# A change to a kernel

A Trainium2 kernel in raw Bass. Each change is traced through the code before it is run; then its result is given, and at the end why.

## The inputs

The reference program's inputs, by name, type and shape:

~~~text
x: float32 [32, 64, 128]
ctx_1024: float32 [32, 64, 128]
L0_xattn_w_q: float32 [128, 128]
L0_xattn_w_k: float32 [128, 128]
L0_xattn_w_v: float32 [128, 128]
L0_ffn_shared_w1: float32 [512, 128]
L0_ffn_shared_w2: float32 [128, 512]
L0_ffn_experts_w1: float32 [8, 512, 128]
L0_ffn_experts_w2: float32 [8, 128, 512]
L0_ffn_gate_w: float32 [8, 128]
~~~

## The kernel

This version passes the check below. Parts that the changes do not touch are left out, as marked.

~~~python
from contextlib import ExitStack
import concourse.bass as bass
from concourse import mybir
P = 128
F32 = mybir.dt.float32
I32 = mybir.dt.int32
U32 = mybir.dt.uint32
BF16 = mybir.dt.bfloat16
ALU = mybir.AluOpType
ACT = mybir.ActivationFunctionType
AX_X = mybir.AxisListType.X
EPS = 1e-5
MASKED = -1.0e35
TAKEN = -3.0e38
RSQRT_MAGIC = float(0x5F3759DF)
THIRDS = ((0, 3), (3, 6), (6, 8))
HIGH_AHEAD = 3
ROW = 132
NOWHERE = 1 << 20
EARLY = 12
PEELED = 5
U = 3
def expert_blocks(tokens, experts):
    return 2 * tokens // P + experts - 1
def build(nc, acts, w_small, w1_cols, w2_cols, out_rows, routed, picked):
    QUADS, _, _, QW = acts.shape
    QT = QW // P
    TILES = QUADS * QT
    D = P
    T = TILES * P
    NE = w1_cols.shape[1] - 1
    HID = w1_cols.shape[2]
    HC = HID // P
    S = 64
    GT = 8
    GROUPS = TILES // GT
    QG = GT // QT
    SCALE = 1.0 / D ** 0.5
    REGION = T + P
    BLOCKS = expert_blocks(T, NE)
    SPARE = BLOCKS - 2 * T // P
    TURNS = BLOCKS // U
    assert BLOCKS == TURNS * U
    with ExitStack() as ctx:
        def sb(name, shape, dt=F32):
            return ctx.enter_context(nc.sbuf_tensor(name, shape, dt))
        def sem(name):
            return ctx.enter_context(nc.semaphore(name))
        acts_sb = sb("acts_sb", [P, QUADS, 3, QW])
        def x_cols_of(q):
            return acts_sb[:, q, 0, :]
        def x_tile(i):
            return acts_sb[:, i // QT, 1, (i % QT) * D:(i % QT + 1) * D]
        def c_cols(at, n):
            return acts_sb[:, at // QW, 2, at % QW:at % QW + n]
        W_EARLY, W_ALL = 2 * D, w_small.shape[1]
        EXT = D + NE + 1
# ... lines 58 to 69 left out
        before = sb("before", [P, P], BF16)
        rank_key = sb("rank_key", [P, GT, NE])
        region_start = sb("region_start", [P, GT, NE])
        block_no = sb("block_no", [1, BLOCKS])
        ones8 = sb("ones8", [1, NE])
        empty_row = sb("empty_row", [P, ROW])
        wq_c = sb("wq_c", [P, D])
        qk_w = sb("qk_w", [P, D])
        tT = sb("tT", [P, T])
# ... lines 79 to 95 left out
        sent = sb("sent", [P, TILES, 2, ROW])
        x2nT = sb("x2nT", [P, T])
        gw_c = sb("gw_c", [P, NE])
        first = sb("first", [P, GT, NE])
# ... lines 100 to 119 left out
        ends = sb("ends", [1, NE])
        real = sb("real", [1, BLOCKS])
        passed = sb("passed", [1, BLOCKS, NE])
        passed2 = sb("passed2", [1, BLOCKS, NE])
        of_f = sb("of_f", [1, BLOCKS])
        row_f = sb("row_f", [1, BLOCKS])
        block_expert = sb("block_expert", [1, BLOCKS], I32)
        block_row = sb("block_row", [1, BLOCKS], I32)
        tail_row = sb("tail_row", [1, NE], I32)
        rows_needed = sb("rows_needed", [1, BLOCKS], I32)
        low_landed = sb("low_landed", [1, U], I32)
        is_low = sb("is_low", [1, BLOCKS])
        low_turns = sb("low_turns", [1, U])
        mark_only = sb("mark_only", [1, 1])
        table_loaded = sb("table_loaded", [1, 1])
        dm = sb("dm", [P, TILES])
        low_side = sb("low_side", [P, GT])
        half_turn = sb("half_turn", [P, TILES])
        h_sb = sb("h_sb", [P, 2, HC, QW])
        acc = sb("acc", [P, TILES, D])
        xg = sb("xg", [P, U, ROW])
        xgT = sb("xgT", [P, U, P])
        w1_blk = sb("w1_blk", [P, U, HID])
        hT = sb("hT", [P, U, HID])
        y_sb = sb("y_sb", [P, U, D])
        y_early = sb("y_early", [P, PEELED * U, D])
        goes_to = sb("goes_to", [P, BLOCKS], U32)
        row_gate = sb("row_gate", [P, BLOCKS])
        def y_quad(k, q):
            return acts_sb[:, q, 2 * k, :].rearrange("p (i d) -> p i d", d=D)
        def y_tile(k, i):
            return acts_sb[:, i // QT, 2 * k, (i % QT) * D:(i % QT + 1) * D]
        def ps(name, shape):
            return ctx.enter_context(nc.psum_tensor(name, shape, F32))
        banks = [ps(f"bank{i}", [P, 512]) for i in range(4)]
        wide_ps = ps("wide_ps", [P, 3, 512])
        banks.append(ps("bank7", [P, 512]))
        def o_tile(i, c0, c1):
            return wide_ps[:, i // 3, (i % 3) * EXT + c0:(i % 3) * EXT + c1]
        def o_part(j0, j1, n, c0, c1):
            return wide_ps[:, j0:j1, 0:n * EXT].rearrange("p j (i e) -> p j i e", e=EXT)[:, :, :, c0:c1]
# ... lines 161 to 166 left out
        ps_yb = tuple(wide_ps[:, k, :] for k in range(3))
        RANKS = TILES * NE
# ... lines 169 to 177 left out
        route_consts = sem("route_consts")
# ... lines 179 to 211 left out
        placed = sem("placed")
        sent_low = sem("sent_low")
        sent_high = sem("sent_high")
        rows_ready = sem("rows_ready")
        count_psum = sem("count_psum")
        tails_known = sem("tails_known")
        blocks_known = sem("blocks_known")
        tails_done = sem("tails_done")
        dm_done = sem("dm_done")
        h_psum = sem("h_psum")
        h_sbuf = sem("h_sbuf")
        y_psum = sem("y_psum")
        acc_done = sem("acc_done")
# ... lines 225 to 229 left out
        hT_done = sem("hT_done")
        yb_psum = sem("yb_psum")
        yb_ready = sem("yb_ready")
        yb_sent = [sem(f"yb_sent{u}") for u in range(U)]
        early_sent = sem("early_sent")
        ld_y = [[sem(f"ld_y{k}_{q}") for q in range(QUADS)] for k in range(2)]
        high_added = sem("high_added")
        half_turn_done = sem("half_turn_done")
        stored = sem("stored")
        dve_step = sem("dve_step")
        pool_step = sem("pool_step")
        def all_turns(eng, body, peeled=1):
            for turn in range(peeled):
                for u in range(U):
                    body(turn * U + u, turn, u)
            with eng.Fori(peeled, TURNS - 1) as turn:
                for u in range(U):
                    body(turn * U + u, turn, u)
            for u in range(U):
                body((TURNS - 1) * U + u, TURNS - 1, u)
        block = ctx.enter_context(nc.Block())
        @block.sync
        def _(sp):
            sp.dma_start(w_sb[:, 0:W_EARLY], w_small[:, 0:W_EARLY]).then_inc(ld_w, 16)
            tiles = [slice(q * QT, (q + 1) * QT) for q in range(QUADS)]
            for g in range(GROUPS):
                quads = range(g * QG, (g + 1) * QG)
                for q in quads:
                    sp.dma_start(acts_sb[:, q, 0:2, :], acts[q, :, 0:2, :]).then_inc(ld_x[q], 16)
                    if q == 0:
                        sp.dma_start(w_sb[:, W_EARLY:W_ALL], w_small[:, W_EARLY:W_ALL]).then_inc(ld_w2, 16)
                for q in quads:
                    sp.dma_start(acts_sb[:, q, 2, :], acts[q, :, 2, :]).then_inc(ld_cT[q], 16)
            sp.dma_start(w1_sb[:, NE, :], w1_cols[:, NE, :]).then_inc(ld_shared, 16)
            sp.dma_start(w2_sb[:, NE, :, :], w2_cols[:, NE, :, :]).then_inc(ld_shared, 16)
            sp.wait_ge(route_consts, 1)
            for k in range(SPARE):
                r = k * P
                sp.dma_start(routed[r:r + P, :], empty_row[:]).then_inc(tails_done, 16)
            sp.dma_start(w1_sb[:, 0:NE, :], w1_cols[:, 0:NE, :]).then_inc(ld_experts, 16)
            sp.dma_start(w2_sb[:, 0:NE, :, :], w2_cols[:, 0:NE, :, :]).then_inc(ld_experts, 16)
            sp.wait_ge(tails_known, 1)
            for e in range(NE):
                r = sp.value_load(tail_row[0:1, e:e + 1], min_val=0, max_val=SPARE * P + NE * REGION - P)
                sp.dma_start(routed[bass.ds(r, P), :], empty_row[:]).then_inc(tails_done, 16)
            sp.wait_ge(blocks_known, 1)
            def look_up(b):
                r = sp.value_load(block_row[0:1, bass.ds(b, 1)], min_val=0, max_val=SPARE * P + NE * REGION - P)
                if isinstance(b, int) and b < EARLY:
                    return r, sp.value_load(rows_needed[0:1, b:b + 1], min_val=1, max_val=3)
                return r, None
            ahead = [look_up(b) for b in range(2)]
            sp.wait_ge(tails_done, 16 * (SPARE + NE))
            def load_block(b, turn, u):
                first = isinstance(turn, int) and turn == 0
                r, needed = ahead[b] if first and u < 2 else look_up(b)
                if needed is not None:
                    sp.wait_ge(rows_ready, needed)
                elif isinstance(b, int) and b == EARLY:
                    sp.wait_ge(rows_ready, 3)
                if not first:
                    sp.wait_ge(w1_ready, b - U + 1)
                sp.dma_start(xg[:, u, :], routed[bass.ds(r, P), :]).then_inc(ld_blk[u], 16)
            all_turns(sp, load_block, peeled=EARLY // U + 1)
            sp.wait_ge(early_sent, 16 * PEELED * U)
            landed = [sp.value_load(low_landed[0:1, u:u + 1], min_val=16, max_val=16 * (TURNS - PEELED))
                      for u in range(U)]
            for u in range(U):
                sp.wait_ge(yb_sent[u], landed[u])
            for q in range(QUADS):
                sp.dma_start(y_quad(0, q),
                             picked[q * QW:(q + 1) * QW, :].rearrange("(i p) d -> p i d", p=P)).then_inc(ld_y[0][q], 16)
            for u in range(U):
                sp.wait_ge(yb_sent[u], 16 * (TURNS - PEELED))
            for q in range(QUADS):
                sp.dma_start(y_quad(1, q),
                             picked[T + q * QW:T + (q + 1) * QW, :].rearrange("(i p) d -> p i d", p=P)
                             ).then_inc(ld_y[1][q], 16)
            for q in range(QUADS):
                sp.wait_ge(high_added, q + 1)
                sp.dma_start(out_rows[:, tiles[q], :], acc[:, tiles[q], :]).then_inc(stored, 16)
            sp.wait_ge(stored, 16 * QUADS)
        @block.gpsimd
        def _(pool):
            steps = [0]
            def link(ins):
                steps[0] += 1
                ins.then_inc(pool_step, 1)
                pool.wait_ge(pool_step, steps[0])
            G = nc.gpsimd
            link(G.memset(ident[:], 0.0))
            G.affine_select(out=ident[:], in_=ident[:], compare_op=ALU.not_equal, fill=1.0, base=0,
                            pattern=[[-1, P]], channel_multiplier=1).then_inc(ident_done, 1)
            pool.wait_ge(ident_done, 1)
            link(G.memset(ident_b[:], 0.0))
            link(G.affine_select(out=ident_b[:], in_=ident_b[:], compare_op=ALU.not_equal, fill=1.0, base=0,
# ... lines 326 to 335 left out
            G.memset(v_sb[:, :, EXT - 1], 1.0).then_inc(consts_done, 1)
            pool.wait_ge(consts_done, 1)
            link(G.iota(rank_key[:], pattern=[[0, GT], [-1, NE]], base=NE, channel_multiplier=0,
                        allow_small_or_imprecise_dtypes=True))
# ... lines 340 to 344 left out
            link(G.memset(ones_b[:], 1.0))
            link(G.affine_select(out=before[:], in_=ones_b[:], compare_op=ALU.is_gt, fill=0.0, base=0,
                                 pattern=[[1, P]], channel_multiplier=-1))
            link(G.memset(empty_row[:], 0.0))
            link(G.iota(empty_row[:, D:D + 1].bitcast(I32), pattern=[[0, 1]], base=NOWHERE, channel_multiplier=0))
            link(G.memset(sent[:, :, :, D + 2:ROW], 0.0))
            G.iota(sent[:, :, :, D].bitcast(I32), pattern=[[P, TILES], [T, 2]], base=0,
                   channel_multiplier=1).then_inc(route_consts, 1)
            G.memset(mark_only[:], 0.0).then_inc(rows_ready, 1)
            pool.wait_ge(rows_ready, 1)
            pool.wait_ge(route_consts, 1)
            def inverse_root(dst, var):
                link(G.tensor_scalar(var_eps[:], var, EPS, None, ALU.add))
                return G.tensor_tensor(dst, var_eps[:], minus_half[:], ALU.pow)
            for g in range(GROUPS):
                tiles = slice(g * GT, (g + 1) * GT)
                pool.wait_ge(var1_known, g + 1)
                inverse_root(rstd1[:, tiles], mv1[:, tiles, 1]).then_inc(norm1_known, 1)
                pool.wait_ge(norm1_known, g + 1)
            tiles = slice(0, GT)
            pool.wait_ge(var2_known, 1)
            link(inverse_root(rstd2[:, tiles], mv2[:, tiles, 1]))
            link(G.tensor_tensor(shift2[:, tiles], mv2[:, tiles, 0], rstd2[:, tiles], ALU.mult))
            G.tensor_scalar(shift2[:, tiles], shift2[:, tiles], -1.0, None, ALU.mult).then_inc(norm2_known[0], 1)
            def send(i, k):
                g = i // GT
                pool.wait_ge(placed, g + 1)
                if k:
                    pool.wait_ge(copied, g + 1)
                else:
                    pool.wait_ge(x2n_done, i + 1)
                G.indirect_dma_start(routed, bass.IndirectOffsetOnAxis(place[:, i, k:k + 1].bitcast(U32), 0),
                                     sent[:, i, k, :], None).then_inc(sent_high if k else sent_low, 16)
            for i in range(GT):
                send(i, 0)
            for i in range(HIGH_AHEAD):
                send(i, 1)
            for i in range(GT, TILES):
                send(i, 0)
            for i in range(HIGH_AHEAD, TILES):
                send(i, 1)
                if i == 2 * HIGH_AHEAD - 1:
                    pool.wait_ge(sent_low, 16 * TILES)
                    G.memset(mark_only[:], 0.0).then_inc(rows_ready, 1)
                    pool.wait_ge(rows_ready, 2)
            pool.wait_ge(sent_high, 16 * TILES)
            G.memset(mark_only[:], 0.0).then_inc(rows_ready, 1)
            pool.wait_ge(rows_ready, 3)
            for b in range(PEELED * U):
                pool.wait_ge(yb_ready, b + 1)
                G.indirect_dma_start(picked, bass.IndirectOffsetOnAxis(goes_to[:, b:b + 1], 0), y_early[:, b, :], None,
                                     bounds_check=2 * T - 1, oob_is_err=False).then_inc(early_sent, 16)
            for b in range(PEELED * U, BLOCKS):
                u = b % U
                pool.wait_ge(yb_ready, b + 1)
                G.indirect_dma_start(picked, bass.IndirectOffsetOnAxis(goes_to[:, b:b + 1], 0), y_sb[:, u, :], None,
                                     bounds_check=2 * T - 1, oob_is_err=False).then_inc(yb_sent[u], 16)
        @block.tensor
        def _(pe):
            mm = nc.tensor.matmul
            def keep_busy(n):
                for _ in range(n):
                    mm(ps_t[1][:, 0:P], ident[:], ident[:], start=True, stop=True)
# ... lines 408 to 411 left out
            def project_t(q):
                pe.wait_ge(ld_x[q], 16)
                if q == 0:
                    pe.wait_ge(qkw_done, 1)
                if q >= 2:
                    pe.wait_ge(t_sbuf, q - 1)
                mm(ps_t[q % 2][:], qk_w[:], x_cols_of(q), start=True, stop=True).then_inc(t_psum, 1)
            def project_v(g, j):
                i0, i1 = (g * GT + i for i in THIRDS[j])
                pe.wait_ge(ld_cT[(i1 - 1) // QT], 16)
                if g == 0 and j == 0:
                    pe.wait_ge(vg_done, 1)
# ... lines 424 to 431 left out
            def weigh_gates():
                pe.wait_ge(consts_done, 1)
                pe.wait_ge(ld_w2, 16)
                pe.wait_ge(qkw_done, 1)
                mm(ps_small[:, D:D + NE], centre[:], gw_sb, start=True, stop=True).then_inc(gw_psum, 1)
            def weigh_values():
                pe.wait_ge(gw_done, 1)
                mm(ps_small[:, D + NE:D + 2 * NE], wvT_sb, gw_c[:], start=True, stop=True).then_inc(vg_psum, 1)
# ... lines 440 to 462 left out
            def transpose_probs(g):
# ... lines 464 to 466 left out
                else:
                    pe.wait_ge(t_sbuf, QUADS)
                for q in range(QG):
                    for i in range(QT):
# ... lines 471 to 507 left out
            def count():
                pe.wait_ge(o_read, GROUPS)
                for t in range(TILES):
                    last = mm(ps_count[:, 0:NE], ones_b[:], chosen[:, t, :], start=(t == 0), stop=(t == TILES - 1))
                last.then_inc(count_psum, 1)
# ... lines 513 to 524 left out
            def down(q):
                pe.wait_ge(h_sbuf, HC * (q + 1))
                if q == 2:
                    pe.wait_ge(acc_done, 1)
                elif q == 0:
                    pe.wait_ge(x2_done, 3 * GROUPS)
                    pe.wait_ge(o_read, GROUPS)
                for i in range(QT):
                    for c in range(HC):
                        last = mm(ps_y[q][:, i * D:(i + 1) * D], h_sb[:, q % 2, c, i * P:(i + 1) * P],
                                  w2_sb[:, NE, c, :], start=(c == 0), stop=(c == HC - 1))
                last.then_inc(y_psum, 1)
# ... lines 537 to 574 left out
            up(3, 2, HC)
            def turn_rows(b, turn, u):
                pe.wait_ge(ld_blk[u], 16 * (turn + 1))
                if not (isinstance(b, int) and b == 0):
                    pe.wait_ge(xgT_done, b)
                nc.tensor.transpose(ps_xg[:, 0:P], xg[:, u, 0:D], ident[:]).then_inc(xg_psum, 1)
            def block_up(b, u):
                pe.wait_ge(w1_ready, b + 1)
                for c in range(HC):
                    last = mm(ps_hT[u][:, c * P:(c + 1) * P], w1_blk[:, u, c * P:(c + 1) * P], xgT[:, u, :],
                              start=True, stop=True)
                last.then_inc(hT_psum, 1)
            def block_down(b, turn, u):
                e = pe.value_load(block_expert[0:1, bass.ds(b, 1)], min_val=0, max_val=NE)
                pe.wait_ge(hT_done, b + 1)
                if isinstance(b, int) and b == 0:
                    pe.wait_ge(acc_done, QUADS - 1)
                if not (isinstance(turn, int) and turn == 0):
                    pe.wait_ge(yb_ready, b - U + 1)
                for c in range(HC):
                    last = mm(ps_yb[u][:, 0:D], hT[:, u, c * P:(c + 1) * P],
                              w2_sb[:, bass.ds(e, 1), c, :].rearrange("p a d -> p (a d)"),
                              start=(c == 0), stop=(c == HC - 1))
                last.then_inc(yb_psum, 1)
            pe.wait_ge(blocks_known, 1)
            pe.wait_ge(ld_experts, 32)
            pe.wait_ge(h_sbuf, HC * QUADS)
            turn_rows(0, 0, 0)
            turn_rows(1, 0, 1)
            block_up(0, 0)
            def block(b, turn, u):
                last_turn = isinstance(b, int)
                if not last_turn or b + 2 < BLOCKS:
                    turn_rows(b + 2, turn + (u + 2) // U, (u + 2) % U)
                if not last_turn or b + 1 < BLOCKS:
                    block_up(b + 1, (u + 1) % U)
                block_down(b, turn, u)
            all_turns(pe, block)
            down(QUADS - 1)
        @block.scalar
        def _(act):
            A = nc.scalar.activation
            act.wait_ge(qkw_psum, 1)
            A(qk_w[:], ps_small[:, 0:D], ACT.Copy, scale=SCALE).then_inc(qkw_done, 1)
            def evacuate_t(q):
                act.wait_ge(t_psum, q + 1)
                A(tT[:, q * QW:(q + 1) * QW], ps_t[q % 2][:], ACT.Copy).then_inc(t_sbuf, 1)
            def evacuate_v(g, j):
                n, (i0, i1) = 3 * g + j, THIRDS[j]
                act.wait_ge(v_psum, n + 1)
                A(v_sb[:, g * GT + i0:g * GT + i1, 0:EXT - 1],
                  ps_v[n][:, 0:(i1 - i0) * (EXT - 1)].rearrange("p (i e) -> p i e", e=EXT - 1),
                  ACT.Copy).then_inc(v_sbuf, 1)
# ... lines 628 to 642 left out
            def normalise(g, q):
                act.wait_ge(norm2_known[g], 1)
                for i in range(g * GT + q * QT, g * GT + (q + 1) * QT):
                    A(sent[:, i, 0, 0:D], x2[:, i, :], ACT.Identity, bias=shift2[:, i:i + 1],
                      scale=rstd2[:, i:i + 1]).then_inc(x2n_done, 1)
            def evacuate_x2nT(g, q):
                n = QG * g + q
                act.wait_ge(x2nT_psum, n + 1)
                A(x2nT[:, n * QW:(n + 1) * QW], ps_x2nT[q][:], ACT.Copy).then_inc(x2nT_done, 1)
            def hidden(q, c0, c1):
                for c in range(c0, c1):
                    act.wait_ge(h_psum, HC * q + c + 1)
                    if q >= 2 and c == 0:
                        act.wait_ge(y_psum, q - 1)
                    A(h_sb[:, q % 2, c, :], ps_up[(q * HC + c) % 2][:], ACT.Silu).then_inc(h_sbuf, 1)
            act.wait_ge(gw_psum, 1)
            A(gw_c[:], ps_small[:, D:D + NE], ACT.Copy).then_inc(gw_done, 1)
# ... lines 660 to 675 left out
            def gate_turn(g):
                tiles = slice(g * GT, (g + 1) * GT)
                act.wait_ge(dm_done, g + 1)
                A(half_turn[:, tiles], dm[:, tiles], ACT.Tanh, scale=0.5).then_inc(half_turn_done, 1)
# ... lines 680 to 697 left out
            def block_hidden(b, turn, u):
                act.wait_ge(hT_psum, b + 1)
                A(hT[:, u, :], ps_hT[u][:], ACT.Silu).then_inc(hT_done, 1)
            all_turns(act, block_hidden)
        @block.vector
        def _(dve):
            steps = [0]
            def link(ins):
                steps[0] += 1
                ins.then_inc(dve_step, 1)
                dve.wait_ge(dve_step, steps[0])
            V = nc.vector
# ... lines 710 to 724 left out
            def statistics1(q):
                dve.wait_ge(ld_x[q], 16)
                last = statistics(x_tile, mv1, range(q * QT, (q + 1) * QT))
                if q % QG == QG - 1:
                    last.then_inc(var1_known, 1)
# ... lines 730 to 740 left out
            def residual(g):
                for j, (i0, i1) in enumerate(THIRDS):
                    dve.wait_ge(o_psum, 3 * g + j + 1)
                    link(V.reciprocal(rsum[:, i0:i1], o_part(j, j + 1, i1 - i0, EXT - 1, EXT)[:, 0, :, 0]))
                    for i in range(i0, i1):
# ... lines 746 to 748 left out
            def statistics2(g):
                dve.wait_ge(x2_done, 3 * (g + 1))
                statistics(lambda i: x2[:, i, :], mv2, range(g * GT, (g + 1) * GT)).then_inc(var2_known, 1)
            def norm2(g):
                tiles = slice(g * GT, (g + 1) * GT)
                dve.wait_ge(var2_known, g + 1)
                rsqrt(rstd2[:, tiles], mv2[:, tiles, 1], newton[:], ve[:])
                V.scalar_tensor_tensor(shift2[:, tiles], mv2[:, tiles, 0], -1.0, rstd2[:, tiles], ALU.mult,
                                       ALU.mult).then_inc(norm2_known[g], 1)
            def logits_of(g):
                for j0, j1, n in ((0, 2, 3), (2, 3, 2)):
# ... lines 760 to 764 left out
                last.then_inc(o_read, 1)
                dve.wait_ge(o_read, g + 1)
                dve.wait_ge(xg_known, QUADS)
                x_part = ps_route[:, g * GT * NE:(g + 1) * GT * NE].rearrange("p (i e) -> p i e", e=NE)
                link(V.tensor_tensor(logits[:], logits[:], x_part, ALU.add))
            def wide(a):
                return a.unsqueeze(2).to_broadcast([P, GT, NE])
            def mark(one_hot, values, top, key):
                link(V.tensor_tensor(tmp[:], values, wide(top), ALU.is_equal))
                link(V.tensor_tensor(tmp[:], tmp[:], rank_key[:], ALU.mult))
                link(V.reduce_max(key, tmp[:], AX_X))
                link(V.tensor_tensor(one_hot, tmp[:], wide(key), ALU.is_equal))
            def choose(g):
# ... lines 778 to 782 left out
                mark(second[:], rest[:], m2[:], key2[:])
                V.tensor_tensor(chosen[:, tiles, :], first[:], second[:], ALU.add).then_inc(chosen_done, 1)
                V.tensor_tensor(dm[:, tiles], m2[:], m1[:], ALU.subtract)
                link(V.tensor_tensor(best_is_low[:, tiles], key1[:], key2[:], ALU.is_gt))
            def gate_arguments(g):
                tiles = slice(g * GT, (g + 1) * GT)
                link(V.tensor_scalar(low_side[:], best_is_low[:, tiles], -2.0, 1.0, ALU.mult, ALU.add))
                link(V.tensor_tensor(dm[:, tiles], dm[:, tiles], low_side[:], ALU.mult))
                dve.wait_ge(norm2_known[g], 1)
                V.tensor_tensor(dm[:, tiles], dm[:, tiles], rstd2[:, tiles], ALU.mult).then_inc(dm_done, 1)
            def put_gates(g):
                tiles = slice(g * GT, (g + 1) * GT)
                dve.wait_ge(half_turn_done, g + 1)
                V.tensor_scalar(sent[:, tiles, 0, D + 1], half_turn[:, tiles], 0.5, 0.5, ALU.mult, ALU.add)
                V.tensor_scalar(sent[:, tiles, 1, D + 1], half_turn[:, tiles], -0.5, 0.5, ALU.mult,
                                ALU.add).then_inc(placed, 1)
            def assign(g):
                dve.wait_ge(rank_psum, g + 1)
                ranks = ps_route[:, RANKS:RANKS + GT * NE].rearrange("p (i e) -> p i e", e=NE)
                V.tensor_tensor(rest[:], ranks, region_start[:], ALU.add).then_inc(rank_read, 1)
                dve.wait_ge(rank_read, g + 1)
                tiles = slice(g * GT, (g + 1) * GT)
                link(V.tensor_tensor(tmp[:], chosen[:, tiles, :], rest[:], ALU.mult))
                V.reduce_max(place_high[:], tmp[:], AX_X)
                link(V.reduce_sum(place_sum[:], tmp[:], AX_X))
                V.tensor_copy(place[:, tiles, 1], place_high[:])
                V.tensor_tensor(place[:, tiles, 0], place_sum[:], place_high[:], ALU.subtract)
            def add_results(k, q):
                dve.wait_ge(ld_y[k][q], 16)
                tiles = slice(q * QT, (q + 1) * QT)
                return V.tensor_tensor(acc[:, tiles, :], acc[:, tiles, :], y_quad(k, q), ALU.add)
            def copy_rows(g):
                tiles = slice(g * GT, (g + 1) * GT)
                dve.wait_ge(x2n_done, GT * (g + 1))
                V.tensor_copy(sent[:, tiles, 1, 0:D], sent[:, tiles, 0, 0:D]).then_inc(copied, 1)
            def plan_blocks():
                dve.wait_ge(count_psum, 1)
                counts = ps_count[0:1, 0:NE]
                V.tensor_tensor(tail_row[:], counts, region_start[0:1, 0, :], ALU.add).then_inc(tails_known, 1)
                link(V.tensor_scalar(count_i[:], counts, float(P - 1), None, ALU.add))
                link(V.tensor_scalar(nblk_i[:], count_i[:], P.bit_length() - 1, None, ALU.logical_shift_right))
                link(V.tensor_copy(nblk[:], nblk_i[:]))
                link(V.tensor_tensor_scan(cum[:], ones8[:], nblk[:], 0.0, ALU.mult, ALU.add))
                V.tensor_scalar(spare_rows[:], cum[:, NE - 1:NE], float(P), -float(2 * T), ALU.mult, ALU.add)
                link(V.tensor_scalar(spare_used[:], cum[:, NE - 1:NE], -1.0, float(BLOCKS), ALU.mult, ALU.add))
                link(V.tensor_scalar(ends[:], cum[:], spare_used[0:1, 0:1], None, ALU.add))
                link(V.tensor_scalar(is_low[:], block_no[:], ends[0:1, NE - 2:NE - 1], None, ALU.is_lt))
                link(V.reduce_sum(low_turns[:], is_low[:, PEELED * U:BLOCKS].rearrange("p (t u) -> p u t", u=U), AX_X))
                V.tensor_scalar(low_landed[:], low_turns[:], 16.0, None, ALU.mult)
                link(V.tensor_scalar(skip[:], nblk[:], -float(P), float(REGION), ALU.mult, ALU.add))
                link(V.tensor_tensor(passed[:], block_no[:].unsqueeze(2).to_broadcast([1, BLOCKS, NE]),
                                     ends[:].unsqueeze(1).to_broadcast([1, BLOCKS, NE]), ALU.is_ge))
                V.tensor_scalar(real[:], block_no[:], spare_used[0:1, 0:1], None, ALU.is_ge)
                link(V.reduce_sum(of_f[:], passed[:], AX_X))
                link(V.tensor_tensor(passed2[:], passed[:], skip[:].unsqueeze(1).to_broadcast([1, BLOCKS, NE]), ALU.mult))
                link(V.reduce_sum(row_f[:], passed2[:], AX_X))
                link(V.tensor_scalar(row_f[:], row_f[:], spare_rows[0:1, 0:1], None, ALU.add))
                link(V.tensor_scalar(passed2[:, :, 0], of_f[:], 1.0, 1.0, ALU.min, ALU.add))
                link(V.tensor_tensor(rows_needed[:], passed2[:, :, 0], real[:], ALU.add))
                link(V.tensor_copy(block_expert[:], of_f[:]))
                V.scalar_tensor_tensor(block_row[:], block_no[:], float(P), row_f[:], ALU.mult,
                                       ALU.add).then_inc(blocks_known, 1)
            def add_shared(q):
                dve.wait_ge(y_psum, q + 1)
                tiles = slice(q * QT, (q + 1) * QT)
                V.tensor_tensor(acc[:, tiles, :], ps_y[q].rearrange("p (i d) -> p i d", i=QT), x2[:, tiles, :],
                                ALU.add).then_inc(acc_done, 1)
            V.memset(probs[:], 0.0).then_inc(probs_clear, 1)
            dve.wait_ge(ld_w, 16)
            link(statistics(lambda i: wq_sb, mv1, range(1)))
            V.tensor_scalar(wq_c[:], wq_sb, mv1[:, 0, 0:1], None, ALU.subtract).then_inc(wq_centred, 1)
            dve.wait_ge(wq_centred, 1)
            statistics1(0)
            statistics1(1)
# ... lines 857 to 862 left out
            logits_of(0)
            dve.wait_ge(route_consts, 1)
            choose(0)
            gate_arguments(0)
# ... lines 867 to 876 left out
            put_gates(1)
            plan_blocks()
            copy_rows(1)
            for q in range(QUADS - 1):
                add_shared(q)
            dve.wait_ge(blocks_known, 1)
            dve.wait_ge(ld_experts, 32)
            def expert_of(b):
                return V.value_load(block_expert[0:1, bass.ds(b, 1)], min_val=0, max_val=NE)
            def stage(b, u, e):
                dve.wait_ge(xg_psum, b + 1)
                V.tensor_copy(xgT[:, u, :], ps_xg[:, 0:P]).then_inc(xgT_done, 1)
                V.tensor_copy(w1_blk[:, u, :], w1_sb[:, bass.ds(e, 1), :].rearrange("p a h -> p (a h)"))
                V.tensor_copy(row_gate[:, bass.ds(b, 1)], xg[:, u, D + 1:D + 2])
                V.tensor_copy(goes_to[:, bass.ds(b, 1)], xg[:, u, D:D + 1].bitcast(U32)).then_inc(w1_ready, 1)
            def result(b, turn, u):
                dve.wait_ge(yb_psum, b + 1)
                gate = row_gate[:, bass.ds(b, 1)]
                if isinstance(turn, int) and turn < PEELED:
                    V.tensor_scalar(y_early[:, b, :], ps_yb[u][:, 0:D], gate, None, ALU.mult).then_inc(yb_ready, 1)
                    return
                if not (isinstance(turn, int) and turn == PEELED):
                    dve.wait_ge(yb_sent[u], 16 * (turn - PEELED))
                V.tensor_scalar(y_sb[:, u, :], ps_yb[u][:, 0:D], gate, None, ALU.mult).then_inc(yb_ready, 1)
            stage(0, 0, expert_of(0))
            stage(1, 1, expert_of(1))
            def block(b, turn, u):
                more = not isinstance(b, int) or b + 2 < BLOCKS
                if more:
                    e = expert_of(b + 2)
                if not isinstance(b, int) or b > 0:
                    result(b - 1, turn if u else turn - 1, (u - 1) % U)
                if more:
                    stage(b + 2, (u + 2) % U, e)
            all_turns(dve, block, peeled=PEELED + 1)
            result(BLOCKS - 1, TURNS - 1, U - 1)
            for q in range(QUADS - 1):
                add_results(0, q)
            add_shared(QUADS - 1)
            dve.wait_ge(acc_done, QUADS)
            link(add_results(0, QUADS - 1))
            for q in range(QUADS):
                add_results(1, q).then_inc(high_added, 1)
def kernel(x, ctx_1024, L0_xattn_w_q, L0_xattn_w_k, L0_xattn_w_v, L0_ffn_shared_w1, L0_ffn_shared_w2,
           L0_ffn_experts_w1, L0_ffn_experts_w2, L0_ffn_gate_w):
    import numpy as np
    import concourse.bacc as bacc
    from concourse.bass_utils import run_bass_kernel_spmd
    B, S, D = x.shape
    tiles = B * S // P
    QW = 4 * P
    quads = B * S // QW
    HID = L0_ffn_shared_w1.shape[0]
    NE = L0_ffn_gate_w.shape[0]
    w1 = np.concatenate([np.asarray(L0_ffn_experts_w1), np.asarray(L0_ffn_shared_w1)[None]])
    w2 = np.concatenate([np.asarray(L0_ffn_experts_w2), np.asarray(L0_ffn_shared_w2)[None]])
    laid_out = {
        "acts": np.stack([np.asarray(x).reshape(quads, QW, D).transpose(0, 2, 1),
                          np.asarray(x).reshape(quads, QW // P, P, D).transpose(0, 2, 1, 3).reshape(quads, P, QW),
                          np.asarray(ctx_1024).reshape(quads, QW, D).transpose(0, 2, 1)], axis=2),
        "w_small": np.concatenate([np.asarray(L0_xattn_w_q).T, np.asarray(L0_xattn_w_k).T,
                                   np.asarray(L0_xattn_w_v).T, np.asarray(L0_ffn_gate_w).T,
                                   np.asarray(L0_xattn_w_v)], axis=1),
        "w1_cols": w1.transpose(2, 0, 1),
        "w2_cols": w2.transpose(2, 0, 1).reshape(HID // P, P, NE + 1, D).transpose(1, 2, 0, 3),
    }
    nc = bacc.Bacc("TRN2", target_bir_lowering=False, num_devices=1)
    arrays, args = {}, []
    for name, a in laid_out.items():
        arrays[name] = np.ascontiguousarray(a)
        args.append(nc.dram_tensor(name, a.shape, mybir.dt.from_np(a.dtype), kind="ExternalInput").ap())
    args.append(nc.dram_tensor("out_rows", (P, tiles, D), F32, kind="ExternalOutput").ap())
    spare = expert_blocks(B * S, NE) - 2 * B * S // P
    args.append(nc.dram_tensor("routed", (NE * (B * S + P) + spare * P, ROW), F32, kind="Internal").ap())
    args.append(nc.dram_tensor("picked", (2 * B * S, D), F32, kind="Internal").ap())
    build(nc, *args)
    r = run_bass_kernel_spmd(nc, [arrays], core_ids=[0])
    return np.ascontiguousarray(r.results[0]["out_rows"].transpose(1, 0, 2)).reshape(B, S, D)
~~~

## The check

Each version is built for the chip and then run in the instruction-level simulator with its race detector on. The run must end, and the outputs must be finite and agree with the reference within bounds. A version can fail by a data race, a semaphore race, a deadlock, NaN or inf, wrong values, a read of memory that it has not written, or a refusal by the build. The simulator fills memory that was never written with NaN and refuses most reads of bytes that still belong to an earlier tile. The race detector takes semaphore waits and drains, with what follows from them, as order. Queue order serves between TensorE's matmuls and transposes, except in the row-tile case below; on another engine it does not order a compute instruction's write after an earlier compute instruction's read, whatever the distance. It also counts as data races, when nothing orders them, two engines on one PSUM bank and 32-partition quadrant, reads included; two matmuls from different row tiles of one tiling mode into one bank and quadrant; and two Pool instructions in which different Q7 cores both read or both write the same 16 partitions, the cores being counted from each operand's start partition. A wait on an engine's compute instruction covers its earlier compute instructions. Most reads of SBUF or PSUM bytes last written under another tensor's name are refused, padding included.

## Change 1, to the kernel above

~~~diff
--- before.py
+++ after.py
@@ -16,13 +16,11 @@
 THIRDS = ((0, 3), (3, 6), (6, 8))
 HIGH_AHEAD = 3
 ROW = 132
-NOWHERE = 1 << 20
 EARLY = 12
-PEELED = 5
 U = 3
 def expert_blocks(tokens, experts):
     return 2 * tokens // P + experts - 1
-def build(nc, acts, w_small, w1_cols, w2_cols, out_rows, routed, picked):
+def build(nc, acts, w_small, w1_cols, w2_cols, out, routed):
     QUADS, _, _, QW = acts.shape
     QT = QW // P
     TILES = QUADS * QT
@@ -41,6 +39,7 @@
     SPARE = BLOCKS - 2 * T // P
     TURNS = BLOCKS // U
     assert BLOCKS == TURNS * U
+    SENT = 16 * (TILES + 1)
     with ExitStack() as ctx:
         def sb(name, shape, dt=F32):
             return ctx.enter_context(nc.sbuf_tensor(name, shape, dt))
@@ -72,7 +71,7 @@
         region_start = sb("region_start", [P, GT, NE])
         block_no = sb("block_no", [1, BLOCKS])
         ones8 = sb("ones8", [1, NE])
-        empty_row = sb("empty_row", [P, ROW])
+        empty_rows = sb("empty_rows", [P, SPARE + 1, ROW])
         wq_c = sb("wq_c", [P, D])
         qk_w = sb("qk_w", [P, D])
         tT = sb("tT", [P, T])
@@ -126,11 +125,10 @@
         block_expert = sb("block_expert", [1, BLOCKS], I32)
         block_row = sb("block_row", [1, BLOCKS], I32)
         tail_row = sb("tail_row", [1, NE], I32)
-        rows_needed = sb("rows_needed", [1, BLOCKS], I32)
-        low_landed = sb("low_landed", [1, U], I32)
-        is_low = sb("is_low", [1, BLOCKS])
-        low_turns = sb("low_turns", [1, U])
-        mark_only = sb("mark_only", [1, 1])
+        low_needed = sb("low_needed", [1, BLOCKS], I32)
+        high_needed = sb("high_needed", [1, BLOCKS], I32)
+        need = sb("need", [1, BLOCKS])
+        added_needed = sb("added_needed", [1, BLOCKS], I32)
         table_loaded = sb("table_loaded", [1, 1])
         dm = sb("dm", [P, TILES])
         low_side = sb("low_side", [P, GT])
@@ -141,14 +139,9 @@
         xgT = sb("xgT", [P, U, P])
         w1_blk = sb("w1_blk", [P, U, HID])
         hT = sb("hT", [P, U, HID])
-        y_sb = sb("y_sb", [P, U, D])
-        y_early = sb("y_early", [P, PEELED * U, D])
+        y_sb = sb("y_sb", [P, BLOCKS, D])
         goes_to = sb("goes_to", [P, BLOCKS], U32)
         row_gate = sb("row_gate", [P, BLOCKS])
-        def y_quad(k, q):
-            return acts_sb[:, q, 2 * k, :].rearrange("p (i d) -> p i d", d=D)
-        def y_tile(k, i):
-            return acts_sb[:, i // QT, 2 * k, (i % QT) * D:(i % QT + 1) * D]
         def ps(name, shape):
             return ctx.enter_context(nc.psum_tensor(name, shape, F32))
         banks = [ps(f"bank{i}", [P, 512]) for i in range(4)]
@@ -212,7 +205,6 @@
         placed = sem("placed")
         sent_low = sem("sent_low")
         sent_high = sem("sent_high")
-        rows_ready = sem("rows_ready")
         count_psum = sem("count_psum")
         tails_known = sem("tails_known")
         blocks_known = sem("blocks_known")
@@ -230,12 +222,10 @@
         hT_done = sem("hT_done")
         yb_psum = sem("yb_psum")
         yb_ready = sem("yb_ready")
-        yb_sent = [sem(f"yb_sent{u}") for u in range(U)]
-        early_sent = sem("early_sent")
-        ld_y = [[sem(f"ld_y{k}_{q}") for q in range(QUADS)] for k in range(2)]
-        high_added = sem("high_added")
+        added = sem("added")
+        stored = sem("stored")
+        waits_known = sem("waits_known")
         half_turn_done = sem("half_turn_done")
-        stored = sem("stored")
         dve_step = sem("dve_step")
         pool_step = sem("pool_step")
         def all_turns(eng, body, peeled=1):
@@ -262,53 +252,42 @@
                     sp.dma_start(acts_sb[:, q, 2, :], acts[q, :, 2, :]).then_inc(ld_cT[q], 16)
             sp.dma_start(w1_sb[:, NE, :], w1_cols[:, NE, :]).then_inc(ld_shared, 16)
             sp.dma_start(w2_sb[:, NE, :, :], w2_cols[:, NE, :, :]).then_inc(ld_shared, 16)
-            sp.wait_ge(route_consts, 1)
-            for k in range(SPARE):
-                r = k * P
-                sp.dma_start(routed[r:r + P, :], empty_row[:]).then_inc(tails_done, 16)
             sp.dma_start(w1_sb[:, 0:NE, :], w1_cols[:, 0:NE, :]).then_inc(ld_experts, 16)
             sp.dma_start(w2_sb[:, 0:NE, :, :], w2_cols[:, 0:NE, :, :]).then_inc(ld_experts, 16)
             sp.wait_ge(tails_known, 1)
             for e in range(NE):
                 r = sp.value_load(tail_row[0:1, e:e + 1], min_val=0, max_val=SPARE * P + NE * REGION - P)
-                sp.dma_start(routed[bass.ds(r, P), :], empty_row[:]).then_inc(tails_done, 16)
+                sp.dma_start(routed[bass.ds(r, P), :], empty_rows[:, SPARE, :]).then_inc(tails_done, 16)
             sp.wait_ge(blocks_known, 1)
             def look_up(b):
                 r = sp.value_load(block_row[0:1, bass.ds(b, 1)], min_val=0, max_val=SPARE * P + NE * REGION - P)
                 if isinstance(b, int) and b < EARLY:
-                    return r, sp.value_load(rows_needed[0:1, b:b + 1], min_val=1, max_val=3)
-                return r, None
+                    return (r, sp.value_load(low_needed[0:1, b:b + 1], min_val=16, max_val=SENT),
+                            sp.value_load(high_needed[0:1, b:b + 1], min_val=16, max_val=SENT))
+                return r, None, None
             ahead = [look_up(b) for b in range(2)]
-            sp.wait_ge(tails_done, 16 * (SPARE + NE))
+            sp.wait_ge(tails_done, 16 * NE)
+            sp.wait_ge(added, 16)
             def load_block(b, turn, u):
                 first = isinstance(turn, int) and turn == 0
-                r, needed = ahead[b] if first and u < 2 else look_up(b)
-                if needed is not None:
-                    sp.wait_ge(rows_ready, needed)
+                r, low, high = ahead[b] if first and u < 2 else look_up(b)
+                if low is not None:
+                    sp.wait_ge(sent_low, low)
+                    sp.wait_ge(sent_high, high)
                 elif isinstance(b, int) and b == EARLY:
-                    sp.wait_ge(rows_ready, 3)
+                    sp.wait_ge(sent_low, SENT)
+                    sp.wait_ge(sent_high, SENT)
                 if not first:
                     sp.wait_ge(w1_ready, b - U + 1)
                 sp.dma_start(xg[:, u, :], routed[bass.ds(r, P), :]).then_inc(ld_blk[u], 16)
+                if first and u == U - 1:
+                    for q in range(QUADS):
+                        sp.wait_ge(acc_done, q + 1)
+                        sp.dma_start(out[0:T, :].rearrange("(p i) d -> p i d", i=TILES)[:, tiles[q], :],
+                                     acc[:, tiles[q], :]).then_inc(stored, 16)
             all_turns(sp, load_block, peeled=EARLY // U + 1)
-            sp.wait_ge(early_sent, 16 * PEELED * U)
-            landed = [sp.value_load(low_landed[0:1, u:u + 1], min_val=16, max_val=16 * (TURNS - PEELED))
-                      for u in range(U)]
-            for u in range(U):
-                sp.wait_ge(yb_sent[u], landed[u])
-            for q in range(QUADS):
-                sp.dma_start(y_quad(0, q),
-                             picked[q * QW:(q + 1) * QW, :].rearrange("(i p) d -> p i d", p=P)).then_inc(ld_y[0][q], 16)
-            for u in range(U):
-                sp.wait_ge(yb_sent[u], 16 * (TURNS - PEELED))
-            for q in range(QUADS):
-                sp.dma_start(y_quad(1, q),
-                             picked[T + q * QW:T + (q + 1) * QW, :].rearrange("(i p) d -> p i d", p=P)
-                             ).then_inc(ld_y[1][q], 16)
-            for q in range(QUADS):
-                sp.wait_ge(high_added, q + 1)
-                sp.dma_start(out_rows[:, tiles[q], :], acc[:, tiles[q], :]).then_inc(stored, 16)
             sp.wait_ge(stored, 16 * QUADS)
+            sp.wait_ge(added, 16 * (1 + BLOCKS))
         @block.gpsimd
         def _(pool):
             steps = [0]
@@ -345,13 +324,11 @@
             link(G.memset(ones_b[:], 1.0))
             link(G.affine_select(out=before[:], in_=ones_b[:], compare_op=ALU.is_gt, fill=0.0, base=0,
                                  pattern=[[1, P]], channel_multiplier=-1))
-            link(G.memset(empty_row[:], 0.0))
-            link(G.iota(empty_row[:, D:D + 1].bitcast(I32), pattern=[[0, 1]], base=NOWHERE, channel_multiplier=0))
+            link(G.memset(empty_rows[:], 0.0))
+            link(G.iota(empty_rows[:, :, D].bitcast(I32), pattern=[[P, SPARE + 1]], base=T, channel_multiplier=1))
             link(G.memset(sent[:, :, :, D + 2:ROW], 0.0))
-            G.iota(sent[:, :, :, D].bitcast(I32), pattern=[[P, TILES], [T, 2]], base=0,
-                   channel_multiplier=1).then_inc(route_consts, 1)
-            G.memset(mark_only[:], 0.0).then_inc(rows_ready, 1)
-            pool.wait_ge(rows_ready, 1)
+            G.iota(sent[:, :, :, D].bitcast(I32), pattern=[[1, TILES], [0, 2]], base=0,
+                   channel_multiplier=TILES).then_inc(route_consts, 1)
             pool.wait_ge(route_consts, 1)
             def inverse_root(dst, var):
                 link(G.tensor_scalar(var_eps[:], var, EPS, None, ALU.add))
@@ -361,6 +338,10 @@
                 pool.wait_ge(var1_known, g + 1)
                 inverse_root(rstd1[:, tiles], mv1[:, tiles, 1]).then_inc(norm1_known, 1)
                 pool.wait_ge(norm1_known, g + 1)
+            spare_cut = (0, SPARE // 3, 2 * SPARE // 3, SPARE)
+            for k0, k1, landed in zip(spare_cut[:-1], spare_cut[1:], (sent_low, sent_high, added)):
+                pool.dma_start(routed[k0 * P:k1 * P, :].rearrange("(k p) d -> p k d", p=P),
+                               empty_rows[:, k0:k1, :]).then_inc(landed, 16)
             tiles = slice(0, GT)
             pool.wait_ge(var2_known, 1)
             link(inverse_root(rstd2[:, tiles], mv2[:, tiles, 1]))
@@ -375,6 +356,9 @@
                     pool.wait_ge(x2n_done, i + 1)
                 G.indirect_dma_start(routed, bass.IndirectOffsetOnAxis(place[:, i, k:k + 1].bitcast(U32), 0),
                                      sent[:, i, k, :], None).then_inc(sent_high if k else sent_low, 16)
+            pool.wait_ge(sent_low, 16)
+            pool.wait_ge(sent_high, 16)
+            pool.wait_ge(added, 16)
             for i in range(GT):
                 send(i, 0)
             for i in range(HIGH_AHEAD):
@@ -383,22 +367,14 @@
                 send(i, 0)
             for i in range(HIGH_AHEAD, TILES):
                 send(i, 1)
-                if i == 2 * HIGH_AHEAD - 1:
-                    pool.wait_ge(sent_low, 16 * TILES)
-                    G.memset(mark_only[:], 0.0).then_inc(rows_ready, 1)
-                    pool.wait_ge(rows_ready, 2)
-            pool.wait_ge(sent_high, 16 * TILES)
-            G.memset(mark_only[:], 0.0).then_inc(rows_ready, 1)
-            pool.wait_ge(rows_ready, 3)
-            for b in range(PEELED * U):
+            pool.wait_ge(waits_known, 1)
+            pool.wait_ge(stored, 16 * QUADS)
+            for b in range(BLOCKS):
+                needed = pool.value_load(added_needed[0:1, b:b + 1], min_val=16, max_val=16 * BLOCKS)
                 pool.wait_ge(yb_ready, b + 1)
-                G.indirect_dma_start(picked, bass.IndirectOffsetOnAxis(goes_to[:, b:b + 1], 0), y_early[:, b, :], None,
-                                     bounds_check=2 * T - 1, oob_is_err=False).then_inc(early_sent, 16)
-            for b in range(PEELED * U, BLOCKS):
-                u = b % U
-                pool.wait_ge(yb_ready, b + 1)
-                G.indirect_dma_start(picked, bass.IndirectOffsetOnAxis(goes_to[:, b:b + 1], 0), y_sb[:, u, :], None,
-                                     bounds_check=2 * T - 1, oob_is_err=False).then_inc(yb_sent[u], 16)
+                pool.wait_ge(added, needed)
+                G.indirect_dma_start(out, bass.IndirectOffsetOnAxis(goes_to[:, b:b + 1], 0), y_sb[:, b, :], None,
+                                     compute_op=ALU.add).then_inc(added, 16)
         @block.tensor
         def _(pe):
             mm = nc.tensor.matmul
@@ -598,9 +574,9 @@
                 last.then_inc(yb_psum, 1)
             pe.wait_ge(blocks_known, 1)
             pe.wait_ge(ld_experts, 32)
-            pe.wait_ge(h_sbuf, HC * QUADS)
             turn_rows(0, 0, 0)
             turn_rows(1, 0, 1)
+            down(QUADS - 1)
             block_up(0, 0)
             def block(b, turn, u):
                 last_turn = isinstance(b, int)
@@ -610,7 +586,6 @@
                     block_up(b + 1, (u + 1) % U)
                 block_down(b, turn, u)
             all_turns(pe, block)
-            down(QUADS - 1)
         @block.scalar
         def _(act):
             A = nc.scalar.activation
@@ -807,10 +782,6 @@
                 link(V.reduce_sum(place_sum[:], tmp[:], AX_X))
                 V.tensor_copy(place[:, tiles, 1], place_high[:])
                 V.tensor_tensor(place[:, tiles, 0], place_sum[:], place_high[:], ALU.subtract)
-            def add_results(k, q):
-                dve.wait_ge(ld_y[k][q], 16)
-                tiles = slice(q * QT, (q + 1) * QT)
-                return V.tensor_tensor(acc[:, tiles, :], acc[:, tiles, :], y_quad(k, q), ALU.add)
             def copy_rows(g):
                 tiles = slice(g * GT, (g + 1) * GT)
                 dve.wait_ge(x2n_done, GT * (g + 1))
@@ -826,9 +797,6 @@
                 V.tensor_scalar(spare_rows[:], cum[:, NE - 1:NE], float(P), -float(2 * T), ALU.mult, ALU.add)
                 link(V.tensor_scalar(spare_used[:], cum[:, NE - 1:NE], -1.0, float(BLOCKS), ALU.mult, ALU.add))
                 link(V.tensor_scalar(ends[:], cum[:], spare_used[0:1, 0:1], None, ALU.add))
-                link(V.tensor_scalar(is_low[:], block_no[:], ends[0:1, NE - 2:NE - 1], None, ALU.is_lt))
-                link(V.reduce_sum(low_turns[:], is_low[:, PEELED * U:BLOCKS].rearrange("p (t u) -> p u t", u=U), AX_X))
-                V.tensor_scalar(low_landed[:], low_turns[:], 16.0, None, ALU.mult)
                 link(V.tensor_scalar(skip[:], nblk[:], -float(P), float(REGION), ALU.mult, ALU.add))
                 link(V.tensor_tensor(passed[:], block_no[:].unsqueeze(2).to_broadcast([1, BLOCKS, NE]),
                                      ends[:].unsqueeze(1).to_broadcast([1, BLOCKS, NE]), ALU.is_ge))
@@ -837,11 +805,17 @@
                 link(V.tensor_tensor(passed2[:], passed[:], skip[:].unsqueeze(1).to_broadcast([1, BLOCKS, NE]), ALU.mult))
                 link(V.reduce_sum(row_f[:], passed2[:], AX_X))
                 link(V.tensor_scalar(row_f[:], row_f[:], spare_rows[0:1, 0:1], None, ALU.add))
-                link(V.tensor_scalar(passed2[:, :, 0], of_f[:], 1.0, 1.0, ALU.min, ALU.add))
-                link(V.tensor_tensor(rows_needed[:], passed2[:, :, 0], real[:], ALU.add))
+                V.tensor_scalar(low_needed[:], real[:], float(16 * TILES), 16.0, ALU.mult, ALU.add)
+                link(V.tensor_scalar(need[:], of_f[:], 1.0, None, ALU.min))
+                V.tensor_scalar(high_needed[:], need[:], float(16 * TILES), 16.0, ALU.mult, ALU.add)
                 link(V.tensor_copy(block_expert[:], of_f[:]))
                 V.scalar_tensor_tensor(block_row[:], block_no[:], float(P), row_f[:], ALU.mult,
                                        ALU.add).then_inc(blocks_known, 1)
+            def plan_waits():
+                dve.wait_ge(blocks_known, 1)
+                link(V.tensor_tensor(passed2[:], passed[:], ends[:].unsqueeze(1).to_broadcast([1, BLOCKS, NE]), ALU.mult))
+                link(V.reduce_max(need[:], passed2[:], AX_X))
+                V.tensor_scalar(added_needed[:], need[:], 16.0, 16.0, ALU.mult, ALU.add).then_inc(waits_known, 1)
             def add_shared(q):
                 dve.wait_ge(y_psum, q + 1)
                 tiles = slice(q * QT, (q + 1) * QT)
@@ -877,9 +851,9 @@
             put_gates(1)
             plan_blocks()
             copy_rows(1)
+            plan_waits()
             for q in range(QUADS - 1):
                 add_shared(q)
-            dve.wait_ge(blocks_known, 1)
             dve.wait_ge(ld_experts, 32)
             def expert_of(b):
                 return V.value_load(block_expert[0:1, bass.ds(b, 1)], min_val=0, max_val=NE)
@@ -892,14 +866,11 @@
             def result(b, turn, u):
                 dve.wait_ge(yb_psum, b + 1)
                 gate = row_gate[:, bass.ds(b, 1)]
-                if isinstance(turn, int) and turn < PEELED:
-                    V.tensor_scalar(y_early[:, b, :], ps_yb[u][:, 0:D], gate, None, ALU.mult).then_inc(yb_ready, 1)
-                    return
-                if not (isinstance(turn, int) and turn == PEELED):
-                    dve.wait_ge(yb_sent[u], 16 * (turn - PEELED))
-                V.tensor_scalar(y_sb[:, u, :], ps_yb[u][:, 0:D], gate, None, ALU.mult).then_inc(yb_ready, 1)
+                V.tensor_scalar(y_sb[:, bass.ds(b, 1), :].rearrange("p a d -> p (a d)"), ps_yb[u][:, 0:D], gate, None,
+                                ALU.mult).then_inc(yb_ready, 1)
             stage(0, 0, expert_of(0))
             stage(1, 1, expert_of(1))
+            add_shared(QUADS - 1)
             def block(b, turn, u):
                 more = not isinstance(b, int) or b + 2 < BLOCKS
                 if more:
@@ -908,15 +879,8 @@
                     result(b - 1, turn if u else turn - 1, (u - 1) % U)
                 if more:
                     stage(b + 2, (u + 2) % U, e)
-            all_turns(dve, block, peeled=PEELED + 1)
+            all_turns(dve, block)
             result(BLOCKS - 1, TURNS - 1, U - 1)
-            for q in range(QUADS - 1):
-                add_results(0, q)
-            add_shared(QUADS - 1)
-            dve.wait_ge(acc_done, QUADS)
-            link(add_results(0, QUADS - 1))
-            for q in range(QUADS):
-                add_results(1, q).then_inc(high_added, 1)
 def kernel(x, ctx_1024, L0_xattn_w_q, L0_xattn_w_k, L0_xattn_w_v, L0_ffn_shared_w1, L0_ffn_shared_w2,
            L0_ffn_experts_w1, L0_ffn_experts_w2, L0_ffn_gate_w):
     import numpy as np
@@ -945,10 +909,10 @@
     for name, a in laid_out.items():
         arrays[name] = np.ascontiguousarray(a)
         args.append(nc.dram_tensor(name, a.shape, mybir.dt.from_np(a.dtype), kind="ExternalInput").ap())
-    args.append(nc.dram_tensor("out_rows", (P, tiles, D), F32, kind="ExternalOutput").ap())
     spare = expert_blocks(B * S, NE) - 2 * B * S // P
+    args.append(nc.dram_tensor("out", (B * S + (spare + 1) * P, D), F32, kind="ExternalOutput").ap())
     args.append(nc.dram_tensor("routed", (NE * (B * S + P) + spare * P, ROW), F32, kind="Internal").ap())
-    args.append(nc.dram_tensor("picked", (2 * B * S, D), F32, kind="Internal").ap())
     build(nc, *args)
     r = run_bass_kernel_spmd(nc, [arrays], core_ids=[0])
-    return np.ascontiguousarray(r.results[0]["out_rows"].transpose(1, 0, 2)).reshape(B, S, D)
+    rows = r.results[0]["out"][:B * S].reshape(P, tiles, D)
+    return np.ascontiguousarray(rows.transpose(1, 0, 2)).reshape(B, S, D)
~~~

### Trace

1. Hunks in order.
- Constants: `NOWHERE` and `PEELED` go, `SENT = 16 * (TILES + 1)` comes. `build` takes `out` in place of `out_rows` and `picked`.
- SBUF: `empty_rows` becomes [P, SPARE+1, ROW], `y_sb` becomes [P, BLOCKS, D], and `y_early` goes. `low_needed`, `high_needed`, `need` and `added_needed` are new.
- Semaphores: `rows_ready`, `yb_sent`, `early_sent`, `ld_y` and `high_added` go. `added` and `waits_known` come.
- SP: spare stores and the `route_consts` wait go. Loads wait on `sent_low` and `sent_high`. `acc` is stored to `out` after block 2.
- Pool: three spare DMAs, new row ids, accumulating scatters into `out`.
- PE: `down(QUADS - 1)` moves ahead of `block_up(0)`, and the `h_sbuf` wait goes.
- DVE: `plan_waits` is new, `add_shared(3)` moves after `stage(1)`, the add loops go, and `all_turns` peels one turn.
- Host: `out` has B*S + (spare+1)*P rows, and only the first B*S are returned.

2. Working sizes. `gate_turn` and `norm2` use groups of GT = 8. With QUADS = 4, TILES = 16, T = 2048 and NE = 8: BLOCKS = 32+7 = 39, TURNS = 13, SPARE = 7, SENT = 272. Symbolic results do not depend on these.

3. Does SP still see `empty_rows` written? `sp.wait_ge(route_consts, 1)` is gone. SP waits `tails_known`, which DVE raises in `plan_blocks`, after `dve.wait_ge(route_consts, 1)`. Pool raises `route_consts` after the linked memset and iota. The chain Pool, DVE, SP orders the read.

4. Can different increments meet the `sent_low` and `sent_high` waits? `spare_cut` is (0, 2, 4, 7): three DMAs, 16 each on `sent_low`, `sent_high`, `added`. Pool waits 16 on all three before any `send`. So 16 means the spare DMA alone, and 272 means it and all 16 sends. `low_needed` is 16 or 256+16 = 272, and `high_needed` likewise. Only these two values are waited for on `sent_low` and `sent_high`.

5. Are early loads covered? Spare blocks have `real` = 0 and `of_f` = 0, so they need 16 and 16, and SP also waits `added` 16. Expert 0 needs low 272 only; expert 0 can never be a token's higher-numbered choice. Later experts have `of_f` ≥ 1, hence 272 on both. b = 12 waits SENT twice, and b = 15 onward follows it. Tails are covered by `tails_done` 16*8.

6. Do the spare addresses agree? With cum = 36, spare_used = 3, spare_rows = 4*128 and b = 0 reads rows 512..639. b = 3 reads row 896 = SPARE*P, expert 0's region. All spare rows read come from the three DMAs.

7. DVE hazards in planning. `low_needed` reads `real`, issued before the linked `of_f`; a later wait covers it. `high_needed` reads `need` after a link. `plan_waits` overwrites `passed2` and `need` after `blocks_known`, whose increment follows their readers. `added_needed` is raised through `waits_known`, which Pool awaits. The moved `blocks_known` wait still precedes `expert_of`. These close.

8. Do accumulates collide on a token's row? `need` is the greatest `ends` not above b, the expert's first block n (0 for spare blocks and expert 0). At n the threshold is 16+16n, and exactly n scatters have been issued, so all must land. At n+1 the threshold is already met; rows within one expert are different tokens. Thus both contributions to a token are ordered.

9. Do padding rows collide? Spare ids are T+128k+p with k = 0..6; tails use k = 7. Within one tail fewer than 128 rows are used, with distinct p. Different experts are ordered by step 8. The highest id is T+1023, within `out`'s T+8*128 rows. No bound is exceeded.

10. Index layout. `sent` ids are i + 16p. The store views `out[0:T]` as "(p i) d", giving row 16p+i. The host reshapes to (P, tiles, D) and transposes. These agree.

11. Is the base written before accumulation? SP does, for each q, `wait_ge(acc_done, q + 1)` and stores into `out[0:T, :]`; Pool does `wait_ge(stored, 16 * QUADS)` before b = 0. Rows 0..2047 are initialised and landed. What writes rows T..T+1023? The only accesses naming `out` are that store, limited to `0:T`, and the scatter with `compute_op=ALU.add`. Nothing initialises the padding.

12. Are those rows then read? An accumulating DMA reads its destination and writes it later, per the Trainium skill. In step 6's case block 0 holds ids T+512..T+639, so its scatter reads 128 rows of `out` never written. If spare_used is 0, the 39 blocks cover 4992 rows for 4096 routed rows, so tails supply padding. Some padding occurs for any routing. The removed code skipped such ids with `bounds_check=2 * T - 1, oob_is_err=False`; no such bound remains. Zero source data does not help: NaN + 0 is NaN. The host drops these rows, so returned values can stay finite, but the read itself is of unwritten memory.

13. Deadlock? SP's `acc_done` 4 needs `down(3)`, which needs `turn_rows(0)` and `turn_rows(1)`, loaded before that wait. DVE reaches `add_shared(3)` after `stage(1)`, needing only those transposes. Results do not wait on Pool, and each `y_sb` slot is written once. The scatter for b waits `yb_ready` b+1. No cycle.

14. PSUM after the PE move. `down(3)` waits `h_sbuf` HC*4 before `block_up(0)`; the two transposes now precede it. Which bank `ps_xg`, `ps_up` and `ps_y[3]` share stands in lines left out, so no finding is drawn. `ps_yb` sits in `wide_ps`, still guarded by `acc_done` QUADS-1 at block 0.

15. Operands. The scatter is issued from GpSimd, where accumulation is allowed. `empty_rows[:, :, D]` has 8 elements for pattern [[P, 8]]. `y_sb` grows to 19968 bytes per partition from 9216 for both former buffers, and `empty_rows` to 4224 from 528; the full SBUF total cannot be formed.

16. Weighing. Ordering, thresholds and layouts hold. The fault found is step 12: accumulation into padding rows of `out` that no instruction initialises, met at the first padded block on every schedule. Under the stated check this should be refused as a read of unwritten memory. The main doubt is whether an external output starts filled with values, since the padding is never returned.

Verdict before the run: it reads memory that it has not written, or goes out of bounds (chance of passing: 45 in 100).

### Result

The version passed the check. It also gave the right result on a Trainium2 chip.

## Why change 1 passed

A near version failed with a semaphore race:

~~~text
SemaphoreRace: SP (I-238) waits for semaphore $150 sent_low >= 1, which can be met by Pool (I-851) (incremented it to 16) and also by Pool (I-941) (incremented it to 256): on hardware the wait may pass after either.
~~~

From that version to this one (the hunks that bear on the fault; 5 others are left out):

~~~diff
--- before.py
+++ after.py
@@ -40,5 +40,5 @@
     TURNS = BLOCKS // U
     assert BLOCKS == TURNS * U
-    BASE = 16 * QUADS
+    SENT = 16 * (TILES + 1)
     with ExitStack() as ctx:
         def sb(name, shape, dt=F32):
@@ -252,7 +253,4 @@
             sp.dma_start(w1_sb[:, NE, :], w1_cols[:, NE, :]).then_inc(ld_shared, 16)
             sp.dma_start(w2_sb[:, NE, :, :], w2_cols[:, NE, :, :]).then_inc(ld_shared, 16)
-            sp.wait_ge(route_consts, 1)
-            sp.dma_start(routed[0:SPARE * P, :].rearrange("(k p) d -> p k d", p=P),
-                         empty_rows[:, 0:SPARE, :]).then_inc(tails_done, 16)
             sp.dma_start(w1_sb[:, 0:NE, :], w1_cols[:, 0:NE, :]).then_inc(ld_experts, 16)
             sp.dma_start(w2_sb[:, 0:NE, :, :], w2_cols[:, 0:NE, :, :]).then_inc(ld_experts, 16)
@@ -265,9 +263,10 @@
                 r = sp.value_load(block_row[0:1, bass.ds(b, 1)], min_val=0, max_val=SPARE * P + NE * REGION - P)
                 if isinstance(b, int) and b < EARLY:
-                    return (r, sp.value_load(low_needed[0:1, b:b + 1], min_val=1, max_val=16 * TILES),
-                            sp.value_load(high_needed[0:1, b:b + 1], min_val=1, max_val=16 * TILES))
+                    return (r, sp.value_load(low_needed[0:1, b:b + 1], min_val=16, max_val=SENT),
+                            sp.value_load(high_needed[0:1, b:b + 1], min_val=16, max_val=SENT))
                 return r, None, None
             ahead = [look_up(b) for b in range(2)]
-            sp.wait_ge(tails_done, 16 * (1 + NE))
+            sp.wait_ge(tails_done, 16 * NE)
+            sp.wait_ge(added, 16)
             def load_block(b, turn, u):
                 first = isinstance(turn, int) and turn == 0
@@ -277,6 +276,6 @@
                     sp.wait_ge(sent_high, high)
                 elif isinstance(b, int) and b == EARLY:
-                    sp.wait_ge(sent_low, 16 * TILES)
-                    sp.wait_ge(sent_high, 16 * TILES)
+                    sp.wait_ge(sent_low, SENT)
+                    sp.wait_ge(sent_high, SENT)
                 if not first:
                     sp.wait_ge(w1_ready, b - U + 1)
@@ -339,4 +339,8 @@
                 inverse_root(rstd1[:, tiles], mv1[:, tiles, 1]).then_inc(norm1_known, 1)
                 pool.wait_ge(norm1_known, g + 1)
+            spare_cut = (0, SPARE // 3, 2 * SPARE // 3, SPARE)
+            for k0, k1, landed in zip(spare_cut[:-1], spare_cut[1:], (sent_low, sent_high, added)):
+                pool.dma_start(routed[k0 * P:k1 * P, :].rearrange("(k p) d -> p k d", p=P),
+                               empty_rows[:, k0:k1, :]).then_inc(landed, 16)
             tiles = slice(0, GT)
             pool.wait_ge(var2_known, 1)
@@ -353,4 +357,7 @@
                 G.indirect_dma_start(routed, bass.IndirectOffsetOnAxis(place[:, i, k:k + 1].bitcast(U32), 0),
                                      sent[:, i, k, :], None).then_inc(sent_high if k else sent_low, 16)
+            pool.wait_ge(sent_low, 16)
+            pool.wait_ge(sent_high, 16)
+            pool.wait_ge(added, 16)
             for i in range(GT):
                 send(i, 0)
@@ -798,7 +806,7 @@
                 link(V.reduce_sum(row_f[:], passed2[:], AX_X))
                 link(V.tensor_scalar(row_f[:], row_f[:], spare_rows[0:1, 0:1], None, ALU.add))
-                V.tensor_scalar(low_needed[:], real[:], float(16 * TILES - 1), 1.0, ALU.mult, ALU.add)
+                V.tensor_scalar(low_needed[:], real[:], float(16 * TILES), 16.0, ALU.mult, ALU.add)
                 link(V.tensor_scalar(need[:], of_f[:], 1.0, None, ALU.min))
-                V.tensor_scalar(high_needed[:], need[:], float(16 * TILES - 1), 1.0, ALU.mult, ALU.add)
+                V.tensor_scalar(high_needed[:], need[:], float(16 * TILES), 16.0, ALU.mult, ALU.add)
                 link(V.tensor_copy(block_expert[:], of_f[:]))
                 V.scalar_tensor_tensor(block_row[:], block_no[:], float(P), row_f[:], ALU.mult,
~~~

The easiest place to break is SP's wait on `sent_low` with a value loaded from `low_needed`. The rule, from the message: a wait must not be one that can also be met by an increment ordered neither after the wait nor after the increments that the wait counts.

In the near version a spare block loaded 1 (`float(16 * TILES - 1), 1.0`). Pool's low sends all add to `sent_low` and nothing ordered the later ones after SP's wait or after the first one's increment, so I-851 (16) and I-941 (256) could each meet it; they are likely the first and sixteenth low sends. The spare rows were already covered by `tails_done`, so that wait guarded no data. Harm on a chip is therefore unlikely, but not run.

Here the first 16 on each semaphore is a spare-row DMA alone. `pool.wait_ge(sent_low, 16)` and its `sent_high` twin stand before every send, so only that DMA can bring the count to 16. The other value is `SENT` = 16 * 17 = 272, the full total. The Trainium skill likewise says that of DMAs sharing a semaphore, a partial count does not show which landed.

The scatters keep the same property: a block starting any expert after expert 0 at block n waits 16 + 16n, all that was issued; spare blocks and expert 0 wait 16, the spare-row DMA that Pool has already awaited. The padding rows of `out` are accumulated into, but the host returns only `[:B * S]`.

The trace in hindsight. Step 12 went wrong: "the read itself is of unwritten memory". The code fact holds: no printed instruction initialises rows T to T+1023 of `out`. What was assumed is that the checker refuses an accumulating DMA into such rows of an `ExternalOutput`. The run refused nothing; whether the simulator pre-fills that tensor or does not count the accumulate's read is not shown.

The printed code did show the limit of any damage: padding ids start at T, real ids stay below T, and `r.results[0]["out"][:B * S]` discards the padding. Even NaN there could not reach a returned row. Step 12 noted this, and step 16 still ranked the read as certain on every schedule. The passing version has this accumulate, and it also ran correctly on the chip.

Step 5 is loose: blocks 13 and 14 also follow b = 12's waits, not only b = 15 onward. Steps 4 and 8 closed the semaphore risk correctly.

To carry over. When a wait's threshold is loaded at run time and many DMAs raise its semaphore, check that each possible value is a total no other increment can reach, unless that increment is ordered after the wait or after the increments that make up the total. When dummy rows replace a bounds check, separate damage to those rows from damage to rows that are returned.
